# A change to a kernel

A Trainium2 kernel in raw Bass. Each change is traced through the code before it is run; then its result is given, and at the end why.

## The inputs

From the reference program:

~~~python
kernel_name = 'mk_xattn_ffn_d1_seqx_r4_d366f7'
~~~

The reference program's inputs, by name, type and shape:

~~~text
x: float32 [2, 1024, 256]
ctx_1024: float32 [2, 77, 256]
L0_xattn_ln_m_g: float32 [256]
L0_xattn_ln_m_b: float32 [256]
L0_xattn_ln_l_g: float32 [256]
L0_xattn_ln_l_b: float32 [256]
L0_xattn_Wq: float32 [256, 1024]
L0_xattn_Wkv: float32 [256, 2048]
L0_xattn_Wout: float32 [1024, 256]
L0_ffn_group_centroids: float32 [8, 256]
L0_ffn_expert_centroids: float32 [32, 256]
L0_ffn_bias: float32 [32]
L0_ffn_wg: float32 [32, 256, 512]
L0_ffn_wu: float32 [32, 256, 512]
L0_ffn_wd: float32 [32, 512, 256]
L0_ffn_sg: float32 [256, 512]
L0_ffn_su: float32 [256, 512]
L0_ffn_sd: float32 [512, 256]
~~~

## The kernel

This version passes the check below. Parts that the changes do not touch are left out, as marked.

~~~python
from contextlib import ExitStack
import concourse.bass as bass
from concourse import mybir
F32 = mybir.dt.float32
F32R = mybir.dt.float32r
I32 = mybir.dt.int32
U32 = mybir.dt.uint32
ALU = mybir.AluOpType
ACT = mybir.ActivationFunctionType
AX = mybir.AxisListType
P = 128
class Chain:
    def __init__(self, eng, sem):
        self.eng, self.sem, self.n = eng, sem, 0
    def done(self, ins):
        self.n += 1
        ins.then_inc(self.sem, 1)
    def wait(self):
        self.eng.wait_ge(self.sem, self.n)
QUADS = 4
KEY_TILES = 9
TURNS = 8
TURNS_B = TURNS // 2
GROUPS = 4
GT = 4
LAST_D = QUADS - 1
LAST_T = TURNS - 1
FILLS = 5
SCATTERS = GT * 4
WPIECES = 3
HIDS = 4
MAX_STEPS = 6
KEY_PIECES = 3
def turn_slots():
    slots = []
    for d in range(QUADS):
# ... lines 37 to 60 left out
        after = {(0, 1): own_max[1:2],
                 (0, 4): own_max[4:5],
                 (0, 6): own_max[5:],
                 (0, 8): [own("row", d, 1), next_max[0], old("sum", prev)],
                 (1, 1): [],
                 (1, 2): [old("norm", prev), next_max[1]],
# ... lines 67 to 89 left out
        for h in range(2):
            for kt in range(KEY_TILES):
                slots.append([own("st", d, h, kt)] + ([own("add", d, h, kt)] if kt else []) + after.get((h, kt), []))
# ... lines 93 to 132 stand in the diff
              ("lo", "k", 0, 0), ("hi", "q", 0, 0, (0, 1)), ("hi", "q", 0, 0, (2, 3)), ("zc",), ("k", 0, 2),
              ("lo", "q", 0, 0), ("hi", "k", 0, 2, (0, 1)), ("k", 0, 1), ("lo", "k", 0, 2), ("bstat", 0),
              ("hi", "k", 0, 1, (0, 1)), ("bstat", 1), ("lo", "k", 0, 1), ("max", 0, 0, 0), ("v", 0, 0),
              ("max", 0, 0, 1), ("max", 0, 0, 2), ("v", 0, 1), ("max", 0, 0, 3), ("max", 0, 0, 4), ("v", 0, 2),
              ("max", 0, 0, 5), ("neg", 0, 0), ("row", 0, 0)]
    plan = [(ev, 0) for ev in before]
    slots, extra = turn_slots(), extra_events()
    ahead = [ev for slot in slots for ev, back in slot if back == -1]
# ... lines 141 to 168 stand in the diff
              wg, wu, wd, sg, su, sd, out):
    B, S, D = x.shape
    CT = ctx_in.shape[1]
# ... lines 172 to 175 left out
    DT = D // P
    QT_N = S // P
    NT = B * QT_N
    NTOK = B * S
    KEYS = S + CT
    KT_N = QT_N + 1
    G, E = group_c.shape[0], expert_c.shape[0]
    TOPG, TOPK = G // 2, 4
    PER_G = E // G
    HID = wg.shape[2]
    HT = HID // P
    CAP = max(1, int(NTOK / E * TOPK * 1.25))
    CAP_TILES = [(c, min(P, CAP - c)) for c in range(0, CAP, P)]
    CTL = len(CAP_TILES)
    SLOTS = E * CAP
    RW = D + 16
    TOK, GATES, IDS = D, D + 1, D + 1 + TOPK
    EPS = 1e-5
    GE = G + E
    FP = 64
    FJ = CAP // FP
    GTOK = GT * P
    PLAN = whole_plan()
    SCORES = [ev for ev, T in PLAN if ev[0] == "st" and T == 0]
    JOB, HI_N = {}, {}
    jobs = 0
    for ev, T in PLAN:
        if ev[0] in JOB_KINDS:
            JOB[ev, T] = jobs
            jobs += 1
        if ev[0] == "down":
            for i in range(4):
                JOB["y", ev[1], i] = jobs
                jobs += 1
# ... lines 210 to 215 stand in the diff
    NCHUNK = NTOK // 512
    O_T = QUADS
    MAX_T = O_T * 2 * MAX_STEPS
# ... lines 219 to 224 left out
    xslots = nc.dram_tensor("x_slots", [SLOTS + NTOK * TOPK, RW], F32, kind="Internal").ap()
# ... lines 226 to 228 left out
    with ExitStack() as stack:
        def sb(name, shape, dt=F32):
            return stack.enter_context(nc.sbuf_tensor(name, shape, dt))
# ... lines 232 to 238 stand in the diff
        mask4 = sb("mask4", [P, 4, P])
        W = DT * HID
        R_KV = 2 * DT * B * KEYS
# ... lines 242 to 244 left out
        R_VALS = 2 * KT_N * 512
        arena = sb("arena", [P, R_VALS + 2 * KT_N * P + DT * 3 * P + 6 * 512])
        def carver(mem, start=0):
            at = [start]
# ... lines 249 to 276 left out
        ws_hi, ws_lo = ([[arena_r[:, lo:lo + W] for lo in slot] for slot in at] for at in (at_hi, at_lo))
# ... lines 278 to 280 left out
        assert 2 * HT * 512 == 4 * S and 2 * DT * CAP <= 2 * DT * 2 * P + 2 * P
        carve = carver(arena)
        w_raw = [carve(3 * W) for _ in range(2)]
# ... lines 284 to 289 stand in the diff
        def gate_up(pieces, i):
# ... lines 291 to 299 stand in the diff
        def h_tile(t):
            return h_row[t // GT][:, t % GT, 0:D]
        route = sb("route", [P, GT * (GE + 3 * E + G)])
        carve = carver(route)
        sc = carve(GT * GE, "p (t g) -> p t g", t=GT)
        masked, chosen, before = (carve(GT * E, "p (t e) -> p t e", t=GT) for _ in range(3))
        gmask = carve(GT * G, "p (t g) -> p t g", t=GT)
        fill = route[0:FP, 0:2 * RW].rearrange("p (j d) -> p j d", j=2)
        z_two = route[:, 0:2 * D].rearrange("p (t d) -> p t d", t=2)
        ident = sb("ident", [P, P])
        lower = sb("lower", [P, P])
        ones = sb("ones", [P, P])
# ... lines 312 to 318 stand in the diff
        mv = sb("mv", [P, NT + B, 2])
        cstats = sb("cstats", [CT, B, 6])
        std = sb("std", [P, NT + B])
# ... lines 322 to 328 stand in the diff
        top8i = sb("top8i", [P, NT, 8], U32)
        topf = sb("topf", [P, NT, TOPK])
        posk = sb("posk", [P, NT, TOPK])
        keep = sb("keep", [P, NT, TOPK])
        dropslot = sb("dropslot", [P, NT, TOPK])
        slot = sb("slot", [P, NT, TOPK], I32)
# ... lines 335 to 348 left out
        ps_t = [stack.enter_context(nc.psum_tensor(f"ps_t{i}", [P, 512], F32)) for i in range(2)]
# ... lines 350 to 353 left out
        small_in, wout_in, w_in = (sem(n) for n in ("small_in", "wout_in", "w_in"))
        init_out, xslots_out, final_out = (sem(n) for n in ("init_out", "xslots_out", "final_out"))
        fill_ready = sem("fill_ready")
        ew_in, down_in = ([sem(f"{name}{i}") for i in range(2)] for name in ("ew_in", "down_in"))
# ... lines 358 to 367 left out
        job_free = [sem(f"job_free{i}") for i in range(2)]
        var_ready, std_ready, z_ready, zt_ready = (sem(n) for n in ("var_ready", "std_ready", "z_ready", "zt_ready"))
# ... lines 370 to 375 left out
        o_ready, o_free, o_normed = (sem(n) for n in ("o_ready", "o_free", "o_normed"))
        h_ready, h_hi, chosen_ready, gate_in, gate_exp, slots_ready = (
            sem(n) for n in ("h_ready", "h_hi", "chosen_ready", "gate_in", "gate_exp", "slots_ready"))
        w_hi_done, w_lo_done, xe_hi_done = (sem(n) for n in ("w_hi_done", "w_lo_done", "xe_hi_done"))
# ... lines 380 to 388 left out
        def bank_free(eng, j, more=0):
            eng.wait_ge(job_free[j % 2], j // 2 + 1 + more)
        def job_done(eng, j, more=0):
            eng.wait_ge(job_free[j % 2], j // 2 + 2 + more)
        def job_filled(eng, j, more=0):
            eng.wait_ge(job_ready[j % 2], j // 2 + 1 + more)
        def pair_of(T, pp):
            return 2 * (T % TURNS_B) + pp
        block = stack.enter_context(nc.Block())
        @block.sync
        def _(sp):
# ... lines 400 to 406 stand in the diff
            sp.dma_start(cen[0:G, :], group_c).then_inc(small_in, 16)
            sp.dma_start(cen[G:GE, :], expert_c).then_inc(small_in, 16)
            sp.dma_start(bias_bc[:, :], e_bias.partition_broadcast(P)).then_inc(small_in, 16)
            def load_pair(hp):
                for i, (w, col) in enumerate(((Wq, 0), (Wkv, 0), (Wkv, INNER))):
                    sp.dma_start(w_hp[:, :, i, :],
                                 w[:, hp * P + col:(hp + 1) * P + col].rearrange("(k p) n -> p k n", p=P))\
                      .then_inc(w_in, 16)
# ... lines 415 to 421 stand in the diff
                                 w).then_inc(ew_in[slot], 16)
            def load_down(slot, w):
                sp.dma_start(down_of(w_raw[slot][:, 2 * W:3 * W]), w).then_inc(down_in[slot], 16)
            def of_expert(w, e):
                return w[bass.ds(e, 1)].rearrange("o (k p) n -> p (o k) n", p=P)
            for n, (ev, T) in enumerate(PLAN):
                if ev[0] == "k" and ev[2] == 1 and (T or ev[1]):
                    pp = ev[1]
                    sp.wait_ge(pair_hi, max(HI_N[("k", pp, i), T] for i in range(3)))
# ... lines 431 to 436 left out
                    load_pair(pair_of(nxt // 2, nxt % 2))
                if ev[0] == "fill":
# ... lines 439 to 452 stand in the diff
                    load_down(1, of_expert(wd, 0))
                if ev[0] == "accout":
# ... lines 455 to 457 left out
                    sp.dma_start(acc[c * 512:(c + 1) * 512, :].rearrange("(t p) d -> p t d", p=P),
                                 x_sb[:, c * 4:c * 4 + 4, :]).then_inc(acc_in, 16)
            sp.wait_ge(xslots_out, 16 * NT * TOPK)
# ... lines 461 to 489 left out
        def _(pool):
# ... lines 491 to 528 left out
            for ev, T in PLAN:
# ... lines 530 to 541 left out
                if kind == "add":
                    _, d, h, kt = ev
                    rows = P if kt < QT_N else CT
                    pool.wait_ge(exp_done, exp_of(T, d, h, kt))
                    total = rowsum[0:rows, d % 2, h, :]
                    if kt > 1:
                        pool.wait_ge(added, add_of(T, d, h, kt - 1))
                    pool.tensor_tensor(total, probsT[0:rows, h, 0, :] if kt == 1 else total, probsT[0:rows, h, kt, :],
                                       ALU.add).then_inc(added, 1)
                if kind == "norm":
# ... lines 552 to 561 stand in the diff
                        pool.wait_ge(slots_ready, g + 1)
                        if g == 0:
                            pool.wait_ge(init_out, 32 * FJ)
                    t, k = i // TOPK, i % TOPK
                    pool.indirect_dma_start(
                        out=xslots[:, :],
                        out_offset=bass.IndirectOffsetOnAxis(ap=slot[:, g * GT + t, k:k + 1].bitcast(U32), axis=0),
                        in_=h_row[g][:, t, :], in_offset=None).then_inc(xslots_out, 16)
            pool.wait_ge(acc_in, 16 * NCHUNK)
            def add(par, turn):
# ... lines 572 to 586 left out
        def _(pe):
# ... lines 588 to 602 left out
            def up(slot, width, ht, x_hi, x_lo, g0):
# ... lines 604 to 632 left out
            for ev, T in PLAN:
# ... lines 634 to 768 left out
                if kind == "pos":
                    pe.wait_ge(chosen_ready, a + 1)
                    pos = bank[:, 0:GT * E]
                    pe.matmul(pos, lower[:, :], chosen.rearrange("p t e -> p (t e)"), start=True, stop=False)
                    pe.matmul(pos, ones[:, :], before.rearrange("p t e -> p (t e)"), start=False, stop=True)\
                      .then_inc(job_ready[jn % 2], 1)
                if kind == "up":
# ... lines 776 to 782 stand in the diff
                    y = [JOB["y", a, i] for i in range(4)]
                    pe.wait_ge(w_lo_done, WPIECES)
                    down(0, [(i * P, P) for i in range(4)], [ps_t[jn % 2][:, 0:D] for jn in y], a * HT,
                         lambda i: bank_free(pe, y[i]), [job_ready[jn % 2] for jn in y])
            for jn in range(J_EXPERT - PADS, J_EXPERT):
                bank_free(pe, jn)
                pe.sem_inc(job_ready[jn % 2], 1)
# ... lines 790 to 821 left out
            last = E // 2 - 1
# ... lines 823 to 828 left out
        def _(dve):
# ... lines 830 to 837 left out
            def spread(src, sts, lo, n, rows=P):
                for t in range(n):
                    seq.done(dve.bn_stats(sts[0:rows, t, :], src[0:rows, t, :]))
                seq.wait()
                for t in range(n):
                    seq.done(dve.bn_aggr(mv[0:rows, lo + t, :], sts[0:rows, t, :]))
                seq.wait()
                dve.sem_inc(var_ready, 1)
# ... lines 846 to 877 left out
            def low_hid(n):
                dve.wait_ge(hid_hi_done, n + 1)
                ht = n % HT
                dve.tensor_tensor(hid_lo[:, ht, :], hid32[ht][:, :], hid_hi[:, ht, :].bitcast(F32), ALU.subtract)\
                   .then_inc(hid_done, 1)
            def top4(g, src, width):
                for i in range(GT):
                    seq.done(dve.max(top8[:, g * GT + i, :], src[:, i, 0:width]))
                seq.wait()
                for i in range(GT):
                    t = g * GT + i
                    seq.done(dve.max_index(top8i[:, t, :], top8[:, t, :], src[:, i, 0:width]))
                seq.wait()
                seq.done(dve.tensor_copy(topf[:, group(g), :], top8i[:, group(g), 0:TOPK]))
                seq.wait()
            def group(g):
                return slice(g * GT, (g + 1) * GT)
            def hot(g, dst, width):
                seq.done(dve.tensor_tensor(dst, topf[:, group(g), :].unsqueeze(3).broadcast_to([P, GT, TOPK, width]),
# ... lines 897 to 909 stand in the diff
                seq.wait()
                seq.done(dve.tensor_scalar(gmask, gmask, -1.0, 1e9, ALU.add, ALU.mult))
                seq.wait()
# ... lines 913 to 926 stand in the diff
                    seq.done(dve.memset(before[:, 0, :], 0.0))
                seq.wait()
# ... lines 929 to 931 left out
                dve.sem_inc(chosen_ready, 1)
                if g < GROUPS - 1:
                    seq.done(dve.tensor_tensor(carries[:, :], before[:, GT - 1, :], chosen[:, GT - 1, :], ALU.add))
            def gates(g):
# ... lines 936 to 941 left out
                seq.done(dve.tensor_scalar(h_row[g][:, :, TOK], dropslot[:, h, 0], -float(SLOTS), 1.0 / TOPK,
                                           ALU.add, ALU.mult))
                seq.wait()
                seq.done(dve.tensor_tensor(gate[:, h, :], posk[:, h, :],
# ... lines 946 to 964 stand in the diff
                seq.done(dve.tensor_copy(h_row[g][:, :, GATES:GATES + TOPK], gate[:, h, :]))
                seq.wait()
                seq.done(dve.tensor_tensor(slot[:, h, :], posk[:, h, :], dropslot[:, h, :], ALU.add))
                seq.wait()
                dve.sem_inc(slots_ready, 1)
# ... lines 970 to 983 left out
            roots_in = 6
            for ev, T in PLAN:
                kind, a = ev[0], ev[1] if len(ev) > 1 else None
                if (ev, T) in JOB:
                    jn = JOB[ev, T]
                    bank, free = ps_t[jn % 2], job_free[jn % 2]
# ... lines 990 to 1011 left out
                if kind == "cenn":
# ... lines 1013 to 1019 left out
                    dve.sem_inc(cen_ready, 1)
                if kind == "zs":
                    if a == 0:
                        dve.wait_ge(init_out, 32 * FJ)
# ... lines 1024 to 1031 stand in the diff
                                                gb[:, 1, k:k + 1], ALU.mult, ALU.add)
                        if k == DT - 1:
                            ins.then_inc(free, 1)
# ... lines 1035 to 1043 left out
                if kind == "lo":
                    _, which, pp, i = ev
                    jn = JOB[ev[1:], T]
                    bank, free = ps_t[jn % 2], job_free[jn % 2]
# ... lines 1048 to 1069 left out
                if kind == "row":
# ... lines 1071 to 1074 left out
                    dve.tensor_tensor(q2[h][r, c:c + 512], bank[r, :],
                                      mask4[r, :, :].rearrange("p a n -> p (a n)"), ALU.mult).then_inc(free, 1)
                if kind == "sum":
                    job_filled(dve, jn)
                    dve.reciprocal(rinv[:, :], bank[:, :]).then_inc(free, 1)
                if kind == "cen":
                    job_filled(dve, jn)
                    dve.tensor_copy(cT[:, a, :], bank[:, 0:GE]).then_inc(free, 1)
                if kind == "out":
                    t = T // TURNS_B * QT_N + a % 2 * GT + ev[2] * 2
                    job_filled(dve, jn)
                    dve.tensor_tensor(x_sb[:, t:t + 2, :], x_sb[:, t:t + 2, :],
# ... lines 1087 to 1107 stand in the diff
                    seq.wait()
                if kind == "low":
                    _, g, k = ev
                    jn = JOB[("turned", g, k), T]
                    c = slice(g * GTOK, (g + 1) * GTOK)
# ... lines 1113 to 1147 stand in the diff
                        job_filled(dve, jn)
                        t = a * GT + i
                        dve.tensor_tensor(x_sb[:, t, :], ps_t[jn % 2][:, 0:D], x_sb[:, t, :], ALU.add)\
                           .then_inc(job_free[jn % 2], 1)
                if kind == "ws1":
                    weights_lo_1 = slice(a * W, (a + 1) * W)
                    dve.wait_ge(w_hi_done, WPIECES + a + 1)
                    dve.tensor_tensor(ws_lo[1][a], w_raw[1][:, weights_lo_1], ws_hi[1][a].bitcast(F32),
                                      ALU.subtract).then_inc(w_lo_done, 1)
# ... lines 1157 to 1163 left out
            def hidden(g0, width, between=None):
                split = width // P * P
                def low(ht):
                    dve.wait_ge(hid_hi_done, g0 + ht + 1)
                    dve.tensor_tensor(hid_lo[:, ht, 0:split], hid32[ht][:, 0:split],
                                      hid_hi[:, ht, 0:split].bitcast(F32), ALU.subtract).then_inc(hid_done, 1)
                for ht in range(HT):
                    dve.wait_ge(hid_done, g0 + ht + 1)
                    dve.wait_ge(silu_done, g0 + ht + 1)
                    dve.tensor_tensor(hid32[ht][:, 0:width], silu[ht % 2][:, 0:width],
                                      ps_st[:, ht % 2, 0:width], ALU.mult).then_inc(gu_free, 1)
                    if ht:
                        low(ht - 1)
                    if between:
                        between(ht)
                low(HT - 1)
# ... lines 1180 to 1213 left out
        def _(act):
# ... lines 1215 to 1232 left out
            def high_hid(n):
                act.wait_ge(gu_free, n + 2 + 1)
                act.activation(hid_hi[:, n % HT, :], hid32[n % HT][:, :], ACT.Copy).then_inc(hid_hi_done, 1)
            act.wait_ge(pair_consts, 1)
            for ev, T in PLAN:
                kind, a = ev[0], ev[1] if len(ev) > 1 else None
                if (ev, T) in JOB:
                    jn = JOB[ev, T]
                    bank, free = ps_t[jn % 2], job_free[jn % 2]
# ... lines 1242 to 1252 left out
                if kind == "zl":
                    c = slice(KEYS + a * 256, KEYS + (a + 1) * 256)
                    job_done(act, JOB[("zt", a), T])
                    act.activation(kvT_hi[:, :, c], kvT[:, :, c], ACT.Copy).then_inc(kv_hi, 1)
                if kind == "root":
                    g = a
                    act.wait_ge(var_ready, stats_in + g + 1)
                    h = slice(g * GT, (g + 1) * GT)
                    act.activation(std[:, h], mv[:, h, 1], ACT.Sqrt, bias=eps[:, :]).then_inc(std_ready, 1)
                    act.activation(rnorm[:, h], mv[:, h, 1], ACT.Sqrt, scale=float(D)).then_inc(std_ready, 1)
                    if g == 1:
# ... lines 1264 to 1269 stand in the diff
                if kind == "gexp":
                    h = slice(a * GT, (a + 1) * GT)
                    act.wait_ge(gate_in, a + 1)
                    act.activation(posk[:, h, :], keep[:, h, :], ACT.Exp).then_inc(gate_exp, 1)
                if kind == "w":
                    act.wait_ge(w_in, (2 * T + a) * 48 + 48)
                    act.activation(w_hi[:, :, :, :], w_hp[:, :, 0:2, :], ACT.Copy).then_inc(w_hi_ready, 1)
# ... lines 1277 to 1297 left out
                if kind == "av" and ev[2] == KT_N - 1:
                    act.wait_ge(o_ready, T * O_T + a + 1)
                    act.activation(oT[:, :], ps_o[:, :], ACT.Copy).then_inc(o_free, 1)
                if kind == "out" and ev[2] == 1:
                    job_filled(act, jn)
                if kind == "st":
                    _, d, h, kt = ev
                    n = SCORES.index(ev)
                    rows = P if kt < QT_N else CT
                    if T or d:
                        act.wait_ge(added, add_of(T, d - 1, h, max(kt, 1)))
# ... lines 1309 to 1327 stand in the diff
                    if a == 2:
                        act.wait_ge(down_in[1], 16)
                    act.activation(ws_hi[1][a], w_raw[1][:, a * W:(a + 1) * W], ACT.Copy).then_inc(w_hi_done, 1)
            def weights_hi(slot, piece):
                act.activation(ws_hi[slot][piece], w_raw[slot][:, piece * W:(piece + 1) * W], ACT.Copy)\
                   .then_inc(w_hi_done, 1)
            def activate(g0, width, between=None):
                split = width // P * P
                def high(ht):
# ... lines 1337 to 1398 left out
~~~

## The check

Each version is built for the chip and then run in the instruction-level simulator with its race detector on. The run must end, and the outputs must be finite and agree with the reference within bounds. A version can fail by a data race, a semaphore race, a deadlock, NaN or inf, wrong values, a read of memory that it has not written, or a refusal by the build. The simulator fills memory that was never written with NaN and refuses most reads of bytes that still belong to an earlier tile. The race detector takes semaphore waits and drains, with what follows from them, as order. Queue order serves between TensorE's matmuls and transposes, except in the row-tile case below; on another engine it does not order a compute instruction's write after an earlier compute instruction's read, whatever the distance. It also counts as data races, when nothing orders them, two engines on one PSUM bank and 32-partition quadrant, reads included; two matmuls from different row tiles of one tiling mode into one bank and quadrant; and two Pool instructions in which different Q7 cores both read or both write the same 16 partitions, the cores being counted from each operand's start partition. A wait on an engine's compute instruction covers its earlier compute instructions. Most reads of SBUF or PSUM bytes last written under another tensor's name are refused, padding included.

## Change 1, to the kernel above

~~~diff
--- before.py
+++ after.py
@@ -93,40 +93,86 @@
     return slots
 def extra_events():
     extra = {}
-    def put(T, d, h, kt, *events):
-        extra.setdefault((T, d, h, kt), []).extend(events)
-    for j, (T, d) in enumerate(((0, 1), (0, 2), (0, 3), (1, 0), (1, 1))):
-        put(T, d, 0, 6, ("fill", j))
-    put(0, 0, 0, 4, ("cenn",))
-    for i, (T, d) in enumerate(((1, 2), (2, 0), (2, 2), (3, 0))):
-        put(T, d, 0, 7, ("zs", i))
-        put(T, d, 1, 7, ("zt", i))
-        put(T, d, 1, 8, ("zl", i))
-    put(4, 0, 0, 6, ("stat", 0))
-    put(4, 1, 0, 1, ("stat", 1))
-    put(4, 1, 0, 6, ("root", 0), ("root", 1))
-    for g, (T, d) in enumerate(((4, 2), (6, 2))):
-        put(T, d - 1, 1, 7, ("normed", g))
-        put(T, d, 0, 1, ("turned", g, 0))
-        put(T, d, 0, 2, ("low", g, 0))
-        put(T, d, 0, 5, ("turned", g, 1))
-        put(T, d, 0, 6, ("low", g, 1))
-        put(T, d, 0, 7, ("score", g))
-        put(T, d, 1, 0, ("top", g))
-        put(T, d, 1, 1, ("mask", g))
-        put(T, d, 1, 5, ("best", g))
-        put(T, d, 1, 8, ("hot", g))
-        put(T, d + 1, 0, 1, ("gexp", g))
-        put(T, d + 1, 0, 6, ("gates", g))
-        put(T + 1, 0, 0, 4, ("pos", g))
-        put(T + 1, 0, 0, 7, ("places", g))
+    def put(block, h, kt, place, *events):
+        extra.setdefault((block // QUADS, block % QUADS, h, kt), []).extend((place, ev) for ev in events)
+    def a(block, *events):
+        put(block, 1, 3, "mid", *events)
+    def b(block, *events):
+        put(block, 1, 6, "row", *events)
+    def c(block, *events):
+        put(block, 0, 5, "end", *events)
+    def d(block, *events):
+        put(block, 1, 8, "end", *events)
+    def ring(block, *events):
+        put(block, 1, 0, "end", *events)
+    def ring_early(block, *events):
+        put(block, 0, 2, "end", *events)
+    for j in range(FILLS):
+        put(1 + j, 0, 6, "end", ("fill", j))
+    a(0, ("cenn",))
+    for i in range(4):
+        a(6 + 2 * i, ("zs", i))
+        ring(7 + 2 * i, ("zt", i))
+        a(7 + 2 * i, ("ze", i))
+        d(7 + 2 * i, ("zl", i))
+    a(16, ("stat_a", 0))
+    b(16, ("stat_b", 0))
+    a(17, ("stat_a", 1))
+    b(17, ("stat_b", 1))
+    put(17, 1, 7, "end", ("root", 0), ("root", 1))
+    a(18, ("norm_a", 0))
+    b(18, ("norm_b", 0))
+    d(18, ("norm_c", 0))
+    ring(19, ("turned", 0, 0))
+    a(19, ("low", 0, 0))
+    b(19, ("norm_a", 1))
+    d(19, ("norm_b", 1))
+    ring_early(20, ("turned", 0, 1))
+    c(20, ("low", 0, 1))
+    ring(20, ("score", 0))
+    a(20, ("scored", 0), ("top", 0))
+    b(20, ("mask_a", 0))
+    d(20, ("mask_b", 0))
+    a(21, ("best_a", 0))
+    b(21, ("best_b", 0))
+    d(21, ("norm_c", 1))
+    put(22, 0, 4, "end", ("gexp", 0))
+    c(22, ("hot_a", 0))
+    a(22, ("hot_b", 0))
+    b(22, ("hot_c", 0))
+    d(22, ("gates", 0))
+    ring(23, ("pos", 0))
+    a(23, ("places_a", 0))
+    b(23, ("places_b", 0))
+    ring_early(24, ("turned", 1, 0))
+    c(24, ("low", 1, 0))
+    ring(24, ("turned", 1, 1))
+    a(24, ("low", 1, 1))
+    ring(25, ("score", 1))
+    a(25, ("scored", 1), ("top", 1))
+    b(25, ("mask_a", 1))
+    d(25, ("mask_b", 1))
+    c(26, ("best_a", 1))
+    a(26, ("best_b", 1), ("hot_a", 1))
+    b(26, ("hot_b", 1))
+    d(26, ("hot_c", 1))
+    put(26, 1, 4, "end", ("gexp", 1))
+    ring(27, ("pos", 1))
+    a(27, ("places_a", 1))
+    b(27, ("gates", 1))
+    d(27, ("places_b", 1))
     spots = [(0, 2), (0, 7), (1, 2), (1, 7)]
     for i in range(SCATTERS):
-        put(5, 1 + i // 4, *spots[i % 4], ("scat", 0, i)) if i < 12 else put(6, 0, *spots[i % 4], ("scat", 0, i))
-        put(7, 0, 1, (1, 3, 5, 8)[i], ("scat", 1, i)) if i < 4 else put(7, i // 4, *spots[i % 4], ("scat", 1, i))
-    put(LAST_T, LAST_D, 1, 6, ("wload",))
-    put(LAST_T, LAST_D, 1, 7, ("stat", 2))
-    put(LAST_T, LAST_D, 1, 8, ("root", 2), ("ws", 0), ("ws", 1))
+        put(24 + i // 4, *spots[i % 4], "end", ("scat", 0, i))
+        put(28 + i // 4, *spots[i % 4], "end", ("scat", 1, i))
+    put(30, 0, 6, "end", ("wload", 0))
+    put(30, 1, 7, "end", ("ws", 0))
+    c(31, ("wl", 0))
+    put(31, 0, 6, "end", ("wload", 1))
+    put(31, 1, 5, "end", ("ws", 1))
+    put(31, 1, 6, "end", ("wl", 1), ("wload", 2))
+    put(31, 1, 7, "end", ("stat_a", 2), ("stat_b", 2))
+    put(31, 1, 8, "end", ("root", 2))
     return extra
 def whole_plan():
     before = [("w", 0), ("kv", 0), ("zn",), ("k", 0, 0), ("hi", "k", 0, 0, (0, 1)), ("q", 0, 0), ("kv", 1),
@@ -141,28 +187,40 @@
     assert set(ahead) <= set(before), set(ahead) - set(before)
     for T in range(TURNS):
         for slot in slots:
-            for ev, back in slot:
+            more = extra.get((T,) + slot[0][0][1:], [])
+            for n, (ev, back) in enumerate(slot):
+                place = "row" if ev[0] == "row" else "mid" if n == len(slot) - 1 else None
+                plan += [(new, T) for at, new in more if at == place]
                 if 0 <= T - back < TURNS:
                     plan.append((ev, T - back))
                 elif T == 0 and ev[0] == "out":
                     plan.append((("cen", ev[2]), 0))
-            plan += [(ev, T) for ev in extra.get((T,) + slot[0][0][1:], [])]
+            plan += [(new, T) for at, new in more if at == "end"]
     end = [ev for slot in slots for ev, back in slot if back == 1]
     assert [ev[0] for ev in end] == ["av"] * 3 + ["sum", "norm", "out", "out"]
     scats = [[("scat", g, i) for i in range(SCATTERS)] for g in range(GROUPS)]
-    def ups(c, *hts):
-        return [("up", c, ht) for ht in hts]
-    tail = end[:3] + [("normed", 2), end[3], ("turned", 2, 0), ("turned", 2, 1), ("low", 2, 0), ("low", 2, 1),
-                      end[4], ("ws", 2), ("score", 2), end[5], end[6], ("stat", 3), ("root", 3)]
-    tail += ups(0, 0, 1) + [("top", 2), ("mask", 2), ("normed", 3), ("turned", 3, 0), ("turned", 3, 1),
-                            ("low", 3, 0), ("low", 3, 1), ("best", 2), ("hot", 2), ("gexp", 2)]
-    tail += ups(0, 2, 3) + [("score", 3), ("pos", 2), ("gates", 2), ("places", 2)] + scats[2]
-    tail += [("low_hid", 0), ("down", 0), ("top", 3), ("mask", 3), ("best", 3), ("hot", 3), ("gexp", 3), ("accout", 0)]
-    tail += ups(1, 0, 1) + [("pos", 3), ("gates", 3), ("places", 3)] + scats[3] + ups(1, 2, 3)
-    tail += [("low_hid", 1), ("down", 1), ("accout", 1)]
-    tail += ups(2, 0, 1, 2, 3) + [("low_hid", 2), ("down", 2), ("accout", 2)]
-    tail += ups(3, 0) + [("ws1", 0)] + ups(3, 1) + [("ws1", 1)] + ups(3, 2) + [("ws1", 2)] + ups(3, 3)
-    tail += [("low_hid", 3), ("down", 3), ("accout", 3)]
+    av, total, norm, outs = end[:3], end[3], end[4], end[5:]
+    def hidden(c, ht):
+        return [("up", c, ht), ("silu", c, ht)] + ([("high", c, ht - 1)] if ht else []) + \
+               [("hid", c, ht)] + ([("lowh", c, ht - 1)] if ht else [])
+    def last(c):
+        return [("high", c, HIDS - 1), ("lowh", c, HIDS - 1), ("down", c), ("accout", c)]
+    tail = av + [("up", 0, 0), ("norm_a", 2), ("norm_b", 2), total, ("silu", 0, 0), ("up", 0, 1), ("turned", 2, 0),
+                 ("turned", 2, 1), ("hid", 0, 0), norm, ("silu", 0, 1), ("low", 2, 0), ("low", 2, 1), ("hid", 0, 1),
+                 ("ws", 2), ("wl", 2), ("norm_c", 2), ("up", 0, 2), ("score", 2), ("scored", 2)] + outs
+    tail += [("silu", 0, 2), ("high", 0, 0), ("lowh", 0, 0), ("hid", 0, 2), ("stat_a", 3), ("stat_b", 3), ("root", 3),
+             ("high", 0, 1), ("lowh", 0, 1), ("top", 2), ("up", 0, 3), ("mask_a", 2), ("mask_b", 2), ("silu", 0, 3),
+             ("hid", 0, 3), ("high", 0, 2), ("lowh", 0, 2), ("norm_a", 3), ("norm_b", 3), ("best_a", 2), ("best_b", 2),
+             ("turned", 3, 0), ("turned", 3, 1), ("high", 0, 3), ("lowh", 0, 3), ("hot_a", 2), ("hot_b", 2),
+             ("hot_c", 2), ("gexp", 2), ("low", 3, 0), ("low", 3, 1), ("norm_c", 3), ("pos", 2), ("score", 3),
+             ("gates", 2), ("places_a", 2), ("places_b", 2), ("scored", 3)] + scats[2]
+    tail += [("down", 0), ("accout", 0)] + hidden(1, 0) + [("top", 3), ("mask_a", 3), ("mask_b", 3)] + hidden(1, 1)
+    tail += [("best_a", 3), ("best_b", 3), ("gexp", 3), ("hot_a", 3)] + hidden(1, 2) + [("hot_b", 3), ("hot_c", 3)]
+    tail += hidden(1, 3) + [("pos", 3), ("gates", 3), ("places_a", 3), ("places_b", 3)] + scats[3] + last(1)
+    tail += hidden(2, 0) + hidden(2, 1) + hidden(2, 2) + hidden(2, 3) + last(2)
+    for ht in range(HIDS):
+        tail += hidden(3, ht) + ([("ws1", ht)] if ht < WPIECES else [])
+    tail += last(3)
     return plan + [(ev, LAST_T) for ev in tail]
 JOB_KINDS = ("k", "q", "v", "row", "sum", "out", "cen", "zt", "turned", "score", "pos")
 def xattn_moe(nc, x, ctx_in, ln_m_g, ln_m_b, ln_l_g, ln_l_b, Wq, Wkv, Wout, group_c, expert_c, e_bias,
@@ -210,6 +268,7 @@
         if ev[0] == "hi" and ev[4][-1] == (1 if ev[1] == "k" else 3):
             HI_N[ev[1:4], T] = len(HI_N) + 1
     PADS = jobs % 2
+    TURNED_IN = [T for ev, T in PLAN if ev[0] == "turned" and ev[2] == DT - 1]
     J_EXPERT = jobs + PADS
     assert DT == 2 and KT_N == KEY_TILES and TOPG == TOPK and B == 2 and TURNS == HP and HT == HIDS
     assert FJ == FILLS and FJ * FP == CAP and NT == GROUPS * GT
@@ -232,7 +291,8 @@
         def sem(name):
             return stack.enter_context(nc.semaphore(name))
         x_sb = sb("x_sb", [P, NT, D])
-        ctx_sb = sb("ctx_sb", [CT, B, D])
+        spare = sb("spare", [P, 2 * 512])
+        ctx_sb = spare[0:CT, 0:B * D].rearrange("p (t d) -> p t d", t=B)
         kvT = sb("kvT", [P, DT, B * KEYS])
         wout_sb = sb("wout_sb", [P, HP, D])
         ident4 = sb("ident4", [P, 4, P], F32R)
@@ -284,6 +344,7 @@
         xg, y_sb = ([carve(CTL * n, "p (c n) -> p c n", c=CTL) for _ in range(2)] for n in (RW, D))
         silu = [carve(512) for _ in range(2)]
         assert 6 * W + 2 * CTL * (RW + D) + 2 * 512 <= R_VALS + KT_N * P
+        shared_raw = [arena[:, R_VALS:R_VALS + W]]
         at_hid = [R_VALS + 2 * KT_N * P, R_VALS + KT_N * P, R_VALS + KT_N * P + 512, R_SUM]
         hid32 = [arena[:, lo:lo + 512] for lo in at_hid]
         hT_hi, hT_lo = kvT_hi[:, :, 0:NTOK], kvT_lo[:, :, 0:NTOK]
@@ -291,9 +352,10 @@
             return pieces[i].rearrange("p (k n) -> p k n", k=DT)
         def down_of(piece):
             return piece.rearrange("p (k n) -> p k n", k=HT)
-        at_group = [0, 0, KEYS, 0]
-        h_row = [kvT[:, 0, lo:lo + GT * RW].rearrange("p (t d) -> p t d", t=GT) for lo in at_group]
-        hT = [kvT[:, 1, lo:lo + DT * GTOK].rearrange("p (k n) -> p k n", k=DT) for lo in at_group]
+        h_row = [kvT[:, g % 2, g // 2 * KEYS:g // 2 * KEYS + GT * RW].rearrange("p (t d) -> p t d", t=GT)
+                 for g in range(GROUPS)]
+        hT = [(kvT[:, 0, 0:DT * GTOK] if g == GROUPS - 1 else spare[:, 0:DT * GTOK])
+              .rearrange("p (k n) -> p k n", k=DT) for g in range(GROUPS)]
         onehot, picked = ([hT[g][:, i, :].rearrange("p (t k e) -> p t k e", t=GT, k=TOPK) for g in range(GROUPS)]
                           for i in range(2))
         assert GT * RW <= KEYS and DT * GTOK <= KEYS and GTOK == GT * TOPK * E
@@ -312,7 +374,7 @@
         gb = sb("gb", [P, 4, DT])
         eps = sb("eps", [P, 1])
         bias_bc = sb("bias_bc", [P, E])
-        cen = sb("cen", [GE, D])
+        cen = spare[0:GE, B * D:B * D + D]
         cstat = sb("cstat", [GE, 4])
         cT = sb("cT", [P, DT, GE])
         stats = sb("stats", [P, QT_N, 6])
@@ -322,7 +384,8 @@
         rstd = sb("rstd", [P, NT + B])
         ssq = sb("ssq", [P, NT])
         rnorm = sb("rnorm", [P, NT])
-        sq_junk = sb("sq_junk", [GE, D])
+        sq_junk = spare[0:GE, B * D + D:B * D + 2 * D]
+        pos_of = sb("pos_of", [P, GT, TOPK])
         piece_max = sb("piece_max", [P, 4, KEY_PIECES])
         carries = sb("carries", [P, E])
         top8 = sb("top8", [P, NT, 8])
@@ -400,7 +463,7 @@
             for i in range(2):
                 sp.dma_start(x_sb[:, i * GT:(i + 1) * GT, :],
                              x[0, i * GTOK:(i + 1) * GTOK].rearrange("(t p) d -> p t d", p=P)).then_inc(x_in[i], 16)
-            sp.dma_start(ctx_sb[:, :, :], ctx_in.rearrange("b t d -> t b d")).then_inc(small_in, 16)
+            sp.dma_start(ctx_sb, ctx_in.rearrange("b t d -> t b d")).then_inc(small_in, 16)
             for i, v in enumerate((ln_l_g, ln_l_b, ln_m_g, ln_m_b)):
                 sp.dma_start(gb[:, i, :], v.rearrange("(k p) -> p k", p=P), allow_slow_non_contiguous=True)\
                   .then_inc(small_in, 16)
@@ -415,7 +478,7 @@
             load_pair(0)
             sp.dma_start(x_sb[:, QT_N:NT, :], x[1].rearrange("(t p) d -> p t d", p=P)).then_inc(x_in[2], 16)
             sp.dma_start(wout_sb[:, :, :], Wout.rearrange("(h p) n -> p h n", p=P)).then_inc(wout_in, 16)
-            spare = xslots[0:SLOTS, :].rearrange("(e j p) d -> j p e d", e=E, p=FP)
+            spare_rows = xslots[0:SLOTS, :].rearrange("(e j p) d -> j p e d", e=E, p=FP)
             def load_weights(slot, *parts):
                 for i, w in enumerate(parts):
                     sp.dma_start(w_raw[slot][:, i * W:(i + 1) * W].rearrange("p (k n) -> p k n", n=w.shape[-1]),
@@ -439,14 +502,19 @@
                     j = ev[1]
                     sp.wait_ge(fill_ready, j + 1)
                     sp.dma_start(acc[NTOK + j * FP:NTOK + (j + 1) * FP, :], fill[:, j % 2, 0:D]).then_inc(init_out, 16)
-                    sp.dma_start(spare[j], fill[:, j % 2, :].unsqueeze(1).broadcast_to([FP, E, RW]))\
+                    sp.dma_start(spare_rows[j], fill[:, j % 2, :].unsqueeze(1).broadcast_to([FP, E, RW]))\
                         .then_inc(init_out, 16)
-                if ev[0] == "wload":
+                if ev == ("wload", 0):
+                    sp.wait_ge(o_ready, LAST_T * O_T + 2)
+                    sp.dma_start(gate_up(shared_raw, 0), sg.rearrange("(k p) n -> p k n", p=P)).then_inc(ew_in[0], 16)
+                if ev == ("wload", 1):
+                    sp.wait_ge(w_lo_done, 1)
+                    sp.dma_start(gate_up(shared_raw, 0), su.rearrange("(k p) n -> p k n", p=P)).then_inc(ew_in[0], 16)
+                if ev == ("wload", 2):
                     job_filled(sp, JOB[("out", LAST_D - 1, 1), LAST_T])
                     sp.wait_ge(added, add_of(LAST_T, LAST_D, 0, 5))
-                    load_weights(0, *(w.rearrange("(k p) n -> p k n", p=P) for w in (sg, su)))
                     load_down(0, sd.rearrange("(k p) n -> p k n", p=P))
-                if ev[0] == "sum" and n > PLAN.index((("wload",), LAST_T)):
+                if ev[0] == "sum" and n > PLAN.index((("wload", 2), LAST_T)):
                     job_filled(sp, JOB[ev, T])
                     sp.wait_ge(added, add_of(LAST_T, LAST_D, 1, KT_N - 1))
                     load_weights(1, *(of_expert(w, 0) for w in (wg, wu)))
@@ -552,10 +620,10 @@
                     job_done(pool, JOB[("sum", ev[1]), T])
                     pool.wait_ge(o_free, T * O_T + ev[1] + 2)
                     pool.tensor_tensor(oT[:, :], oT[:, :], rinv[:, :], ALU.mult).then_inc(o_normed, 1)
-                if kind == "ws":
-                    pool.wait_ge(w_hi_done, ev[1] + 1)
-                    pool.tensor_tensor(ws_lo[0][ev[1]], w_raw[0][:, ev[1] * W:(ev[1] + 1) * W],
-                                       ws_hi[0][ev[1]].bitcast(F32), ALU.subtract).then_inc(w_lo_done, 1)
+                if kind == "wl" and ev[1] == 2:
+                    pool.wait_ge(w_hi_done, 3)
+                    pool.tensor_tensor(ws_lo[0][2], w_raw[0][:, 2 * W:3 * W], ws_hi[0][2].bitcast(F32),
+                                       ALU.subtract).then_inc(w_lo_done, 1)
                 if kind == "scat":
                     _, g, i = ev
                     if i == 0:
@@ -776,7 +844,7 @@
                     if a == 0:
                         pe.wait_ge(w_lo_done, 2)
                     if ev[2] == 0:
-                        job_done(pe, JOB[("turned", a, DT - 1), 4 + 2 * a if a < 2 else LAST_T])
+                        job_done(pe, JOB[("turned", a, DT - 1), TURNED_IN[a]])
                     up(0, 512, ev[2], lambda k: hT_hi[:, k, a * 512:(a + 1) * 512],
                        lambda k: hT_lo[:, k, a * 512:(a + 1) * 512], a * HT)
                 if kind == "down":
@@ -897,13 +965,14 @@
                                            iota_e[:, 0:width].unsqueeze(1).unsqueeze(1)
                                            .broadcast_to([P, GT, TOPK, width]), ALU.is_equal))
                 seq.wait()
-            def mask_groups(g):
+            def mask_groups_a(g):
                 gh = picked[g][:, :, :, 0:G]
                 hot(g, gh, G)
                 seq.done(dve.tensor_reduce(gmask, gh.rearrange("p t k g -> p t g k"), AX.X, ALU.add))
                 seq.done(dve.tensor_tensor(sc[:, :, G:GE], sc[:, :, G:GE],
                                            bias_bc[:, :].unsqueeze(1).broadcast_to([P, GT, E]), ALU.add))
                 seq.wait()
+            def mask_groups_b(g):
                 m4 = masked.rearrange("p t (g i) -> p t g i", i=PER_G)
                 seq.done(dve.tensor_tensor(m4, sc[:, :, G:GE].rearrange("p t (g i) -> p t g i", i=PER_G),
                                            gmask.unsqueeze(3).broadcast_to([P, GT, G, PER_G]), ALU.mult))
@@ -913,14 +982,11 @@
                 seq.done(dve.tensor_tensor(m4, m4, gmask.unsqueeze(3).broadcast_to([P, GT, G, PER_G]), ALU.add))
                 seq.wait()
             def best_experts(g):
-                top4(g, masked, E)
                 seq.done(dve.tensor_tensor(keep[:, group(g), :], top8[:, group(g), 0:TOPK],
                                            top8[:, group(g), 0:1].broadcast_to([P, GT, TOPK]), ALU.subtract))
                 seq.wait()
                 dve.sem_inc(gate_in, 1)
             def count_experts(g):
-                hot(g, onehot[g], E)
-                seq.done(dve.tensor_reduce(chosen, onehot[g].rearrange("p t k e -> p t e k"), AX.X, ALU.add))
                 if g:
                     seq.done(dve.tensor_copy(before[:, 0, :], carries[:, :]))
                 else:
@@ -946,19 +1012,21 @@
                                            gsum[:, h].unsqueeze(2).broadcast_to([P, GT, TOPK]), ALU.mult))
                 seq.done(dve.tensor_scalar(topf[:, h, :], topf[:, h, :], float(CAP), None, ALU.mult))
                 seq.wait()
-            def places(g, jn):
+            def places_a(g, jn):
                 h = group(g)
                 job_filled(dve, jn)
                 pos = ps_t[jn % 2][:, 0:GT * E].rearrange("p (t e) -> p t e", t=GT)
                 dve.tensor_tensor(picked[g], onehot[g], pos.unsqueeze(2).broadcast_to([P, GT, TOPK, E]), ALU.mult)\
                    .then_inc(job_free[jn % 2], 1)
                 job_done(dve, jn)
-                seq.done(dve.tensor_reduce(posk[:, h, :], picked[g], AX.X, ALU.add))
-                seq.wait()
-                seq.done(dve.tensor_scalar(keep[:, h, :], posk[:, h, :], float(CAP), None, ALU.is_lt))
+                seq.done(dve.tensor_reduce(pos_of[:, :, :], picked[g], AX.X, ALU.add))
+                seq.wait()
+            def places_b(g):
+                h = group(g)
+                seq.done(dve.tensor_scalar(keep[:, h, :], pos_of[:, :, :], float(CAP), None, ALU.is_lt))
                 seq.done(dve.tensor_tensor(topf[:, h, :], topf[:, h, :], dropslot[:, h, :], ALU.subtract))
                 seq.wait()
-                seq.done(dve.tensor_tensor(posk[:, h, :], posk[:, h, :], topf[:, h, :], ALU.add))
+                seq.done(dve.tensor_tensor(posk[:, h, :], pos_of[:, :, :], topf[:, h, :], ALU.add))
                 seq.done(dve.tensor_tensor(gate[:, h, :], gate[:, h, :], keep[:, h, :], ALU.mult))
                 seq.wait()
                 seq.done(dve.tensor_tensor(posk[:, h, :], posk[:, h, :], keep[:, h, :], ALU.mult))
@@ -1024,8 +1092,10 @@
                     t = QT_N + a * 2
                     scaled(z_two, x_sb[:, t:t + 2, :], t, 2)
                     dve.sem_inc(zs_ready, 1)
-                if kind == "zt":
+                if kind == "ze":
                     c = slice(KEYS + a * 256, KEYS + (a + 1) * 256)
+                    jn = JOB[("zt", a), T]
+                    bank, free = ps_t[jn % 2], job_free[jn % 2]
                     job_filled(dve, jn)
                     for k in range(DT):
                         ins = dve.tensor_scalar(kvT[:, k, c], bank[:, k * 256:(k + 1) * 256], gb[:, 0, k:k + 1],
@@ -1087,21 +1157,31 @@
                                       bank[:, :].rearrange("p (t n) -> p t n", t=2), ALU.add).then_inc(free, 1)
                     if T % TURNS_B == TURNS_B - 1 and a >= 2:
                         job_done(dve, jn)
-                if kind == "stat":
-                    spread(x_sb[:, group(a), :], stats, a * GT, GT)
-                if kind == "normed":
+                if kind == "stat_a":
+                    for t in range(GT):
+                        seq.done(dve.bn_stats(stats[:, t, :], x_sb[:, a * GT + t, :]))
+                    seq.wait()
+                if kind == "stat_b":
+                    for t in range(GT):
+                        seq.done(dve.bn_aggr(mv[:, a * GT + t, :], stats[:, t, :]))
+                    seq.wait()
+                    dve.sem_inc(var_ready, 1)
+                if kind in ("norm_a", "norm_b"):
                     h = group(a)
-                    dve.wait_ge(std_ready, roots_in + 2 + 2 * (a + 1))
-                    if a in (1, 3):
-                        dve.wait_ge(xslots_out, 16 * SCATTERS * (1 if a == 1 else 2))
-                    seq.done(dve.reciprocal(rstd[:, h], std[:, h]))
-                    seq.wait()
-                    for t in range(a * GT, (a + 1) * GT):
+                    if kind == "norm_a":
+                        dve.wait_ge(std_ready, roots_in + 2 + 2 * (a + 1))
+                        seq.done(dve.reciprocal(rstd[:, h], std[:, h]))
+                        seq.wait()
+                    for t in range(a * GT, a * GT + 2) if kind == "norm_a" else range(a * GT + 2, (a + 1) * GT):
                         seq.done(dve.tensor_scalar(h_tile(t), x_sb[:, t, :], mv[:, t, 0:1], rstd[:, t:t + 1],
                                                    ALU.subtract, ALU.mult))
+                    if kind == "norm_b":
+                        seq.wait()
+                        dve.sem_inc(h_ready, 1)
+                if kind == "norm_c":
+                    h = group(a)
                     seq.done(dve.tensor_tensor(rnorm[:, h], rnorm[:, h], rstd[:, h], ALU.mult))
                     seq.wait()
-                    dve.sem_inc(h_ready, 1)
                     seq.done(dve.tensor_scalar(rnorm[:, h], rnorm[:, h], 1e-12, None, ALU.max))
                     seq.wait()
                     seq.done(dve.reciprocal(ssq[:, h], rnorm[:, h]))
@@ -1113,35 +1193,49 @@
                     dve.wait_ge(h_hi, g * DT + k + 1)
                     dve.tensor_tensor(hT_lo[:, k, c], ps_t[jn % 2][:, :], hT_hi[:, k, c].bitcast(F32), ALU.subtract)\
                        .then_inc(job_free[jn % 2], 1)
-                if kind == "score":
+                if kind == "scored":
+                    jn = JOB[("score", a), T]
                     job_filled(dve, jn)
-                    dve.tensor_tensor(sc, bank[:, 0:GT * GE].rearrange("p (t g) -> p t g", t=GT),
+                    dve.tensor_tensor(sc, ps_t[jn % 2][:, 0:GT * GE].rearrange("p (t g) -> p t g", t=GT),
                                       ssq[:, group(a)].unsqueeze(2).broadcast_to([P, GT, GE]), ALU.mult)\
-                       .then_inc(free, 1)
+                       .then_inc(job_free[jn % 2], 1)
                 if kind == "top":
                     job_done(dve, JOB[("score", a), T])
                     top4(a, sc, G)
-                if kind == "mask":
-                    mask_groups(a)
-                if kind == "best":
+                if kind == "mask_a":
+                    mask_groups_a(a)
+                if kind == "mask_b":
+                    mask_groups_b(a)
+                if kind == "best_a":
+                    top4(a, masked, E)
+                if kind == "best_b":
                     best_experts(a)
-                if kind == "hot":
+                if kind == "hot_a":
+                    hot(a, onehot[a], E)
+                if kind == "hot_b":
+                    seq.done(dve.tensor_reduce(chosen, onehot[a].rearrange("p t k e -> p t e k"), AX.X, ALU.add))
+                    seq.wait()
+                if kind == "hot_c":
                     count_experts(a)
                 if kind == "gates":
                     gates(a)
-                if kind == "places":
-                    places(a, JOB[("pos", a), T])
-                if kind == "up":
+                if kind == "places_a":
+                    places_a(a, JOB[("pos", a), T])
+                if kind == "places_b":
+                    places_b(a)
+                if kind == "hid":
                     n = a * HT + ev[2]
                     ht = ev[2]
                     dve.wait_ge(hid_done, n + 1)
                     dve.wait_ge(silu_done, n + 1)
                     dve.tensor_tensor(hid32[ht][:, :], silu[ht % 2][:, :], ps_st[:, ht % 2, :], ALU.mult)\
                        .then_inc(gu_free, 1)
-                    if ht:
-                        low_hid(n - 1)
-                if kind == "low_hid":
-                    low_hid(a * HT + HT - 1)
+                if kind == "lowh":
+                    low_hid(a * HT + ev[2])
+                if kind == "wl" and a < 2:
+                    dve.wait_ge(w_hi_done, a + 1)
+                    dve.tensor_tensor(ws_lo[0][a], shared_raw[0], ws_hi[0][a].bitcast(F32), ALU.subtract)\
+                       .then_inc(w_lo_done, 1)
                 if kind == "down":
                     for i in range(4):
                         jn = JOB["y", a, i]
@@ -1264,6 +1358,8 @@
                         act.preload_act_table(ACT.Exp)
                 if kind == "turned":
                     c = slice(a * GTOK, (a + 1) * GTOK)
+                    if a == GROUPS - 1 and ev[2] == 0:
+                        act.wait_ge(xslots_out, 16 * SCATTERS * 2)
                     job_filled(act, jn)
                     act.activation(hT[a][:, ev[2], :], bank[:, :], ACT.Copy)
                     act.activation(hT_hi[:, ev[2], c], bank[:, :], ACT.Copy).then_inc(h_hi, 1)
@@ -1309,19 +1405,18 @@
                     act.wait_ge(st_ready, T * ST_T + n + 1)
                     act.activation(probsT[0:rows, h, kt, :], ps_st[0:rows, n % 3, :], ACT.Exp).then_inc(exp_done, 1)
                 if kind == "ws":
-                    if a == 0:
-                        act.wait_ge(ew_in[0], 32)
-                    if a == 2:
+                    if a < 2:
+                        act.wait_ge(ew_in[0], 16 * (a + 1))
+                    else:
                         act.wait_ge(down_in[0], 16)
-                    act.activation(ws_hi[0][a], w_raw[0][:, a * W:(a + 1) * W], ACT.Copy).then_inc(w_hi_done, 1)
-                if kind == "up":
+                    raw = shared_raw[0] if a < 2 else w_raw[0][:, 2 * W:3 * W]
+                    act.activation(ws_hi[0][a], raw, ACT.Copy).then_inc(w_hi_done, 1)
+                if kind == "silu":
                     n, ht = a * HT + ev[2], ev[2]
                     act.wait_ge(gu_ready, n + 1)
                     act.activation(silu[ht % 2][:, :], ps_m[:, ht % 2, :], ACT.Silu).then_inc(silu_done, 1)
-                    if ht:
-                        high_hid(n - 1)
-                if kind == "low_hid":
-                    high_hid(a * HT + HT - 1)
+                if kind == "high":
+                    high_hid(a * HT + ev[2])
                 if kind == "ws1":
                     if a == 0:
                         act.wait_ge(ew_in[1], 32)
~~~

### Trace

1. Hunks in order.
 - `extra_events`: new placements "mid", "row", "end"; old events split into parts.
 - `whole_plan`: places the extras and gives a new tail. `TURNED_IN` is added.
 - `spare` [P, 1024] holds `ctx_sb`, `cen`, `sq_junk` and later `hT[0..2]`; `pos_of` is added.
 - `shared_raw` is arena columns R_VALS to R_VALS+W.
 - `h_row` and `hT` move inside `kvT` and `spare`.
 - SP: three `wload` steps on `ew_in[0]` and `down_in[0]`. Pool keeps only `wl` 2.
 - DVE: `zt`, `stat`, `normed`, `score`, `mask`, `best`, `hot`, `places` and `up` are split.
 - ACT: a wait on `xslots_out`, staged `ws`, separate `silu` and `high`.

2. Space. `spare` is 4096 bytes per partition. It replaces `ctx_sb` (2048), `cen` (1024) and `sq_junk` (1024), since D = 256 and B = 2. `pos_of` adds 64 bytes. Growth is negligible.

3. Keys with T. `turned` 0,0 is in block 19 (T=4), while `turned` 0,1, `low` 0,1, `score` 0, `scored` 0 and `top` 0 are in block 20 (T=5). Every printed lookup `JOB[("turned", g, k), T]` has its pair in one T: 19/19, 20/20, 24/24. `zt`/`ze`/`zl` share blocks 7, 9, 11, 13; `score` 1 and `scored` 1 share 25; `pos`/`places_a` share 23 and 27. `up` uses `TURNED_IN`, giving 5, 6, 7, 7 in group order. Closed for the printed lookups.

4. Does `hT[1]` overwrite `onehot[0]` or `picked[0]`, both in `spare`? Their last reads are in `places_a(0)`, block 23 at (1,3), followed by `seq.wait()`. `turned` 1,0 comes in block 24 after (0,2). PE score matmuls of block 24 need the `q2` that DVE writes in the later `row`, and ACT then waits `job_filled`. The chain is DVE to PE to ACT. `hT[2]` in the tail follows `places_a(1)` of block 27 in the same way. `ctx_sb` and `cen` are finished long before block 19. They are the same tensor name, so no foreign-name read arises.

5. `h_row` and `hT[3]`. The rows are `kvT[:,0,0:]`, `kvT[:,1,0:]`, `kvT[:,0,KEYS:]`, `kvT[:,1,KEYS:]`, 4*272 = 1088 columns each, disjoint. Dropping the DVE wait on `xslots_out` is therefore harmless for `h_row`. `hT[3]` at `kvT[:,0,0:1024]` covers `h_row[0]`, whose 16 scatters may be in flight. ACT waits `16 * SCATTERS * 2` = 512, the whole of groups 0 and 1. Can a group 2 scatter help reach 512 early? Pool needs `slots_ready` 3 from `places_b(2)`; DVE reaches that only after `low` 3,0, which waits `h_hi` from ACT's `turned` 3,0, itself after the wait. No mixing.
 The bytes past IDS in each row were written earlier as `kvT`.

6. `shared_raw` placement. R_VALS = 2*9*512 = 9216 and W = 1024, so it is 9216..10240, in the first of two KT_N*P = 1152 column areas. The wait `LAST_T * O_T + 2` = 30 is the second `av` output of T=7 (d=1). `out` maps d%2 to the token half, so d=0,1 belong to the first pair; the first value area would be dead then. The exact carve is left out, but 1024 fits 1152 and the wait fits this reading.
 `silu` starts at 6144 + 2*3*528 = 9312, inside `shared_raw`. `silu(0,0)` waits `gu_ready`, which PE gives after `pe.wait_ge(w_lo_done, 2)`, so both DVE reads of the raw weights are over.

7. Staged weights. `sg` takes `ew_in[0]` to 16; ACT `ws` 0 waits 16; DVE `wl` 0 makes `w_lo_done` 1; SP then loads `su`, total 32; ACT `ws` 1 waits 32; `wl` 1 makes 2. The reload follows both readers of `sg`, because `wl` 0 waited on `w_hi_done`. As the Trainium skill says, two DMAs sharing a semaphore in flight may mix counts; here the second is issued after the first is consumed.
 Can Pool's `wl` 2 supply the second `w_lo_done` in place of `wl` 1? It waits `w_hi_done` 3, from ACT `ws` 2, which follows `silu(0,0)`, which follows PE's passed wait. No.
 `wload` 2 keeps the old waits and writes only 2048..3072, part of the old range.

8. Where do `ws_hi[0][0]`, `ws_hi[0][1]` and their lows lie? They are now written in blocks 30 and 31 instead of at block 31 (1,8). The `at_hi` and `at_lo` lines are left out, so it cannot be shown that the bytes are already dead. This stays an open risk.

9. Ring of two banks in the tail, with `sum` as job j. PE order: up00, sum, up01, t20 (j+1), t21 (j+2), up02, score2 (j+3), out (j+4), out (j+5), up03, t30, t31, pos2, score3, then `down`.
 - t21 needs `sum` freed: DVE does it before `hid` 0,0.
 - score2 needs `low` 2,0, and out needs `low` 2,1; both come before `norm_c`.
 - The second out needs `scored` 2, listed before `outs`; t30 and t31 need the two outs.
 - pos2 needs `low` 3,0 and `chosen_ready` from `hot_c` 2; score3 needs `low` 3,1; y needs `places_a` 2, then `scored` 3.
 up02 needs `hid` 0,0, which DVE runs early. No cycle. `high` n precedes `lowh` n in every listing.

10. In-turn ring. `zt` after (1,0), drained at (1,3); `turned` 0,1 and 1,0 after (0,2), drained at (0,5); `turned` 0,0 and 1,1 after (1,0), drained at (1,3). The slot's other jobs are partly left out. Events with place "row" need a `row` in slot (1,6), also left out. `cen` takes the place of `out`, which follows `norm` at (1,2); `cenn` at (1,3) "mid" can still precede it. No printed line contradicts these.

11. DVE splits. `norm_a` waits after the reciprocal; `norm_b` waits before `h_ready`. `hot_b` waits before `hot_c` uses `chosen`; PE's read of the old `chosen` is covered by `job_filled` in `places_a` of the previous group. In group 1 `places_a` comes before `gates`: the positions go into `pos_of`, so ACT's exponentials in `posk` survive until `gates`. `keep` is overwritten only in `places_b`, after `gates`. `hot_a` reads `topf` before `gates` scales it. `stats` is read and waited in `stat_b` before the next `stat_a`.

12. PSUM. `up(0,0)` now follows `av` directly and writes `ps_st`; the last `av` needs the last exponentials, so ACT's reads of `ps_st` are past. `hid32[1]` and `[2]` lie in the second value area; `hid` 0,1 follows PE `up(0,1)`, hence the last `av`.

13. Weighing: no certain fault was found. The riskiest visible access is `hT[3]` over `h_row[0]`, closed by `act.wait_ge(xslots_out, 16 * SCATTERS * 2)`; `shared_raw` is closed by `o_ready` 30 and `w_lo_done`. The remaining doubt is the earlier write of `ws_hi[0]`, which would be a data race if its bytes were live. A pass is the likelier forecast.

Verdict before the run: it passes the check (chance of passing: 69 in 100).

### Result

The version passed the check. It also gave the right result on a Trainium2 chip.

## Why change 1 passed

A near version failed with a data race:

~~~text
RaceCondition: Single-core race (core 0)
WRITE(kvT) without proper synchronization with prior op READ(kvT) that updates xslots_out to 64, but this WRITE only waited on xslots_out >= 0. The prior op is SDMA packets on SWDGE queue 0 (qPoolDynamic) engines 0,1,2,3,4,5,6,7,8,9,10,11,12,13,14,15 (#5 on engine 0).
Prior Instruction I-1631 :  PL DMACopy out=[dt.float32@x_slots_set:[[272, 18432], [1, 272]]] in=[dt.float32@kvT_set:[[4404, 128], [1, 272]], dt.uint32@slot_set+3:[[64, 128], [1, 1]], R[Pool_last_index_1629]] queue=qPoolDynamic mode=Copy oob_is_err=True cce_op=AluOpType.bypass single_packet=False ant_dge_precooked=False  update:S[xslots_out]+=16
[cut]
~~~

From that version to this one:

~~~diff
--- before.py
+++ after.py
@@ -1359,4 +1359,6 @@
                 if kind == "turned":
                     c = slice(a * GTOK, (a + 1) * GTOK)
+                    if a == GROUPS - 1 and ev[2] == 0:
+                        act.wait_ge(xslots_out, 16 * SCATTERS * 2)
                     job_filled(act, jn)
                     act.activation(hT[a][:, ev[2], :], bank[:, :], ACT.Copy)
~~~

The place most easily broken is the tail's `turned` for group 3. The change puts `hT[3]` on `kvT[:, 0, 0:DT * GTOK]`, 1024 columns, inside `h_row[0]`, the first 1088 columns of the same plane. Group 0's scatters read those rows by DMA. The change also drops DVE's wait on `xslots_out`. That is harmless for the rows, now disjoint per group, but it leaves ACT's copy into `hT[3]` with nothing to order it after the scatters.

`act.wait_ge(xslots_out, 16 * SCATTERS * 2)` closes it: 512 is all 32 scatters of groups 0 and 1. No group 2 scatter can fill the count early. Pool needs `slots_ready` 3 from `places_b(2)`, which DVE reaches only after `low` 3,0, and that waits for this ACT copy through `h_hi`.

The near version lacks only this wait. Its message names a `kvT` read by the scatter that brings `xslots_out` to 64, the fourth of group 0, with 272 columns per row of 4404, and a write that waited on 0. The writer is not named; the first `hT[3]` copy is likely. The rule, on the Trainium skill's DMA page, is that only a full completion count shows a DMA has finished; the message reports a write that waited for none of it.

The trace in hindsight. The forecast was right. Step 5 decided it: it found `hT[3]` over `h_row[0]`, recounted 512, and excluded group 2 increments; the near run fails without exactly that wait. Step 4 rested partly on the left-out `row` schedule, step 6 on the left-out carve of the value areas, step 10 on the left-out slot lists. The open doubt of step 8, whether the `ws_hi[0]` bytes are dead when written in blocks 30 and 31, is settled for the checker by the pass; the chip run shows a right result only.

To carry over. When a change lays a new tile over rows that an earlier scatter DMA reads, and moves or drops the wait on that DMA, check that the first new writer is ordered after the full count of every such scatter, by its own engine's wait or by what follows from other waits and drains, and that no later scatter can supply that count.
